# A change to a kernel

A Trainium2 kernel in raw Bass. Each change is traced through the code before it is run; then its result is given, and at the end why.

## The inputs

The reference program's inputs, by name, type and shape:

~~~text
x: float32 [32, 32, 512]
ctx_768: float32 [32, 257, 384]
mask_BxS2_bf1: bool [32, 257]
L0_xattn_Wq: float32 [512, 512]
L0_xattn_Wk: float32 [384, 512]
L0_xattn_Wv: float32 [384, 512]
L0_xattn_Wo: float32 [512, 512]
L0_attn_Wq: float32 [512, 512]
L0_attn_Wk: float32 [512, 512]
L0_attn_Wv: float32 [512, 512]
L0_attn_Wo: float32 [512, 512]
L0_attn_bo: float32 [512]
L0_ffn_n1_w: float32 [512]
L0_ffn_qkv_w: float32 [1536, 512]
L0_ffn_o_w: float32 [512, 512]
L0_ffn_n2_w: float32 [512]
L0_ffn_gate_w: float32 [8, 512]
L0_ffn_up_w: float32 [2048, 512]
L0_ffn_down_w: float32 [512, 2048]
~~~

## The kernel

This version passes the check below. Parts that the changes do not touch are left out, as marked.

~~~python
from contextlib import ExitStack
import concourse.bass as bass
from concourse import mybir
F32 = mybir.dt.float32
F32R = mybir.dt.float32r
U8 = mybir.dt.uint8
ALU = mybir.AluOpType
ACT = mybir.ActivationFunctionType
AX = mybir.AxisListType
P = 128
D = 512
KC = D // P
CC = 3
HD = 32
SEQ = 32
NB = 32
KEYS = 257
MAIN = KEYS - 1
PAIRS = NB // 2
TILES = NB * SEQ // P
HALVES = 2
HT = TILES // HALVES
HALF = HT * P
HPAIRS = PAIRS // HALVES
NE = 8
SCALE = float(HD) ** -0.5
BIG = 1.0e38
LN_EPS = 1e-5
RMS_EPS = 1e-6
DEN_EPS = 1e-8
TOPK_EPS = 1e-9
CREDIT = 1
UNITS = ["x_wo", "a_v", "a_k", "a_q", "a_wo", "f_v", "f_k", "f_q", "f_wo",
         "up0", "up1", "down0", "down1", "up2", "up3", "down2", "down3"]
NU = len(UNITS)
RING = 3
USE_WO = (0, 16, 32)
USE_V = (4, 20)
USE_KQ = (8, 24)
USE_UP = (36, 44)
USES = 52 // 2
AT_USES = (3, 2)
FREES = 36 // 2
class Chain:
    def __init__(self, eng, sem):
        self.eng, self.sem, self.base, self.n = eng, sem, 0, 0
    def step(self, ins):
        ins.then_inc(self.sem, 1)
        self.n += 1
    def wait(self):
        self.eng.wait_ge(self.sem, self.base + self.n)
    def enter(self, i, per):
        self.before, self.per = self.base + self.n, per
        self.base, self.n = self.before + per * i, 0
    def leave(self, count):
        assert self.n == self.per, self.n
        self.base, self.n = self.before + self.per * count, 0
def wait(eng, sem, value):
    if not isinstance(value, int) or value > 0:
        eng.wait_ge(sem, value)
def stand_alone(eng, passed):
    eng.sem_inc(passed, 1)
def product(pe, out, left, right, first, last):
    pe.matmul(out, left[0], right[0], start=first, stop=False)
    pe.matmul(out, left[0], right[1], start=False, stop=False)
    return pe.matmul(out, left[1], right[0], start=False, stop=last)
class Shared:
    def __init__(self, nc, stack):
        self.raw = stack.enter_context(nc.sbuf_tensor("raw", [P, KC, D], F32))
        self.heads_raw = stack.enter_context(nc.sbuf_tensor("heads_raw", [P, KC, HALF], F32R))
        self.gate_raw = stack.enter_context(nc.sbuf_tensor("gate_raw", [P, KC, NE], F32))
        self.gate_s = [stack.enter_context(nc.sbuf_tensor(f"gate_{part}", [P, KC, P], F32R)) for part in ("hi", "lo")]
        self.rows = [stack.enter_context(nc.sbuf_tensor(name, [P, D], F32)) for name in ("n1_all", "n2_all", "bo_all")]
        self.causal = stack.enter_context(nc.sbuf_tensor("causal", [P, SEQ], F32))
        self.heads_out = [stack.enter_context(nc.semaphore(f"heads_out{i}")) for i in range(2)]
        self.const_in = stack.enter_context(nc.semaphore("const_in"))
        self.gate_step = stack.enter_context(nc.semaphore("gate_step"))
        self.causal_step = stack.enter_context(nc.semaphore("causal_step"))
        self.unit_in = [stack.enter_context(nc.semaphore(f"unit_in{i}")) for i in range(2)]
        self.heads_in = stack.enter_context(nc.semaphore("c_heads_in"))
def load_heads(sp, shared, heads_dram, h):
    sp.dma_start(shared.heads_raw[:].bitcast(F32).rearrange("p t d -> p (t d)").rearrange("p (q n) -> p q n", q=HPAIRS),
                 heads_dram.rearrange("(h q) p n -> h p q n", h=HALVES)[bass.ds(h, 1)]
                 .rearrange("o p q n -> (o p) q n")).then_inc(shared.heads_in, 16)
def build(nc, x, ctx_main, ctx_last, mask, wq, wk, wv, units, gate, n1, n2, bo, out):
    heads_dram = nc.dram_tensor("heads_scratch", (PAIRS, P, 256), F32, kind="Internal").ap()
    vlast_dram = nc.dram_tensor("vlast_scratch", (NB, 4, P), F32, kind="Internal").ap()
    with ExitStack() as stack:
        banks = {}
        for name in ("proj0", "proj1", "tr0", "tr1", "s0", "s1", "o0", "o1"):
            banks[name] = stack.enter_context(nc.psum_tensor(name, [P, 512], F32))
        ident = stack.enter_context(nc.sbuf_tensor("ident", [P, P], F32))
        shared = Shared(nc, stack)
        cross_attention(nc, banks, ident, shared, x, ctx_main, ctx_last, mask, wq, wk, wv,
                        heads_dram, vlast_dram, units, gate, n1, n2, bo)
        rest_of_layer(nc, banks, ident, shared, x, heads_dram, units, out)
def cross_attention(nc, banks, ident, shared, x, ctx_main, ctx_last, mask, wq, wk, wv,
# ... lines 98 to 100 left out
    with ExitStack() as stack:
        def sb(name, shape, dt=F32):
            return stack.enter_context(nc.sbuf_tensor(name, shape, dt))
        def sem(name):
            return stack.enter_context(nc.semaphore(name))
        def split_pair(name, shape):
            return sb(name + "_hi", shape, F32R), sb(name + "_lo", shape, F32R)
        proj = [banks["proj0"], banks["proj1"]]
# ... lines 109 to 123 left out
        v_sb = [sb(f"v_sb{i}", [P, 2, 2, D]) for i in range(2)]
# ... lines 125 to 132 left out
        q_sb = x_hat
        q_diag = split_pair("q_diag", [P, 16, P])
# ... lines 135 to 144 left out
        heads = sb("heads", [P, 8, HD])
        heads_t = [sb(f"heads_t{i}", [P, 8 * SEQ]) for i in range(2)]
        passed_pool, passed_dve, passed_sp = sem("passed_pool"), sem("passed_dve"), sem("passed_sp")
# ... lines 148 to 157 left out
        ctx_ready, mask_ready, k_last_ready = sem("ctx_ready"), sem("mask_ready"), sem("k_last_ready")
# ... lines 159 to 161 left out
        q_full, q_copied, qt_full, q_diag_ready = sem("q_full"), sem("q_copied"), sem("qt_full"), sem("q_diag_ready")
        qt_copied, q_hi_ready, k_hi_ready = sem("qt_copied"), sem("q_hi_ready"), sem("k_hi_ready")
        k_full = [sem(f"k_full{i}") for i in range(2)]
        k_done = [sem(f"k_done{i}") for i in range(2)]
        v_full = [sem(f"v_full{i}") for i in range(2)]
        v_done = [sem(f"v_done{i}") for i in range(2)]
# ... lines 168 to 175 left out
        def _(sp):
            def load_pair(t, par):
                q = 2 * t + par
                sp.dma_start(ctx_raw[par][:], ctx_main[bass.ds(q, 1)].rearrange("o p c n -> (o p) c n")
                             ).then_inc(ctx_in[par], 16)
            def load_mask(t, par):
                q = 2 * t + par
                sp.dma_start(mask_raw[par][:],
                             mask_pairs[bass.ds(q, 1)].rearrange("o b j -> (o b) j").unsqueeze(0)
                             .to_broadcast([P, 2, KEYS])).then_inc(mask_in[par], 16)
            def store_heads(t, par):
                q = 2 * t + par
                sp.wait_ge(heads_ready, q + 1)
                stand_alone(sp, passed_sp)
                sp.dma_start(heads_dram[bass.ds(q, 1)].rearrange("o p n -> (o p) n"), heads_t[par][:]
                             ).then_inc(heads_out[par], 16)
            sp.dma_start(last_raw[:], ctx_last).then_inc(last_in, 16)
            sp.dma_start(wk_raw[:], wk).then_inc(w_in[0], 16)
            load_mask(0, 0)
            load_pair(0, 0)
            sp.dma_start(x_raw[:], x_tiles[0]).then_inc(x_in, 16)
            sp.dma_start(wv_raw, wv).then_inc(w_in[1], 16)
            sp.dma_start(wq_raw[:], wq).then_inc(w_in[2], 16)
            load_mask(0, 1)
            sp.wait_ge(w_lo, 1)
            load_pair(0, 1)
            sp.wait_ge(last_v_done, 1)
            sp.dma_start(vlast_dram, v_last).then_inc(vlast_out, 16)
            sp.wait_ge(vlast_out, 16)
            for a in range(4):
                sp.dma_start(v_last_all[32 * a:32 * a + 32],
                             vlast_dram[:, a, :].unsqueeze(0).to_broadcast([SEQ, NB, P])
                             ).then_inc(vlast_in, 16)
            sp.dma_start(shared.gate_raw[:], gate).then_inc(shared.const_in, 16)
            for row, vector in zip(shared.rows, (n1, n2, bo)):
                sp.dma_start(row[:], vector.unsqueeze(0).to_broadcast([P, D])).then_inc(shared.const_in, 16)
            sp.wait_ge(w_lo, 4)
            for v in range(2):
                sp.dma_start(shared.raw[:, 2 * v:2 * v + 2, :], units[0, :, 2 * v:2 * v + 2, :]
                             ).then_inc(shared.unit_in[v], 16)
            with sp.Fori(0, TILES - 1) as t:
                sp.wait_ge(x_hat_ready, t + 1)
                stand_alone(sp, passed_sp)
                sp.dma_start(x_raw[:], x_tiles[bass.ds(t + 1, 1)].rearrange("o p d -> (o p) d")
                             ).then_inc(x_in, 16)
                for par in range(2):
                    sp.wait_ge(ctx_ready, 2 * t + par + 1)
                    stand_alone(sp, passed_sp)
                    load_pair(t + 1, par)
                    sp.wait_ge(mask_ready, 2 * t + par + 1)
                    stand_alone(sp, passed_sp)
                    load_mask(t + 1, par)
                    store_heads(t, par)
            for par in range(2):
                sp.wait_ge(heads_out[par], 16 * TILES // HALVES + CREDIT)
            load_heads(sp, shared, heads_dram, 0)
            for par in range(2):
                store_heads(TILES - 1, par)
        @block.gpsimd
        def _(pool):
            chain = Chain(pool, pool_step)
            pool.sem_inc(v_full[1], CREDIT)
            def bias_of_mask(t, par):
                q = 2 * t + par
                wait(pool, s_read, 8 * q - 8 + KC)
                pool.wait_ge(mask_in[par], 16 * t + 16)
                stand_alone(pool, passed_pool)
                pool.tensor_scalar(mask_bias[par][:], mask_raw[par][:], BIG, -BIG, ALU.mult, ALU.add
                                   ).then_inc(mask_ready, 1)
            def low_ctx(par):
                hi, lo = ctx_s[par]
                pool.tensor_tensor(lo[:], ctx_raw[par][:], hi[:].bitcast(F32), ALU.subtract
                                   ).then_inc(ctx_ready, 1)
            def split_ctx(t, par):
                q = 2 * t + par
                bias_of_mask(t, par)
                wait(pool, v_full[1], 2 * q - 2 + CREDIT)
                pool.wait_ge(ctx_in[par], 16 * t + 16)
                stand_alone(pool, passed_pool)
                chain.step(pool.tensor_scalar(ctx_s[par][0][:], ctx_raw[par][:], 1.0, None, ALU.mult))
                chain.wait()
                low_ctx(par)
            def root(t):
                pool.wait_ge(var_ready, t + 1)
                stand_alone(pool, passed_pool)
                chain.step(pool.tensor_scalar(var_eps[:], mean_var[:, 1:2], LN_EPS, None, ALU.add))
                chain.wait()
                pool.tensor_tensor(rstd[:], var_eps[:], minus_half[:], ALU.pow).then_inc(rstd_ready, 1)
            for part in last_s:
                pool.memset(part[:].bitcast(F32), 0.0).then_inc(last_zero, 1)
            chain.step(pool.memset(minus_half[:], -0.5))
            chain.step(pool.memset(ident[:], 0.0))
            chain.wait()
            pool.affine_select(out=ident[:], in_=ident[:], compare_op=ALU.not_equal, fill=1.0, base=0,
                               pattern=[[-1, P]], channel_multiplier=1).then_inc(ident_ready, 1)
            root(0)
            pool.wait_ge(first_hi, 1)
            low_ctx(0)
            bias_of_mask(0, 0)
            for part in q_diag:
                pool.memset(part[:].bitcast(F32), 0.0).then_inc(diag_zero, 1)
            for part in k_s:
                pool.memset(part[:, :, :, KEYS:].bitcast(F32), 0.0).then_inc(diag_zero, 1)
            for part in gate_s:
                pool.memset(part[:].bitcast(F32), 0.0).then_inc(gate_step, 1)
            pool.memset(shared.causal[:], 0.0).then_inc(shared.causal_step, 1)
            pool.wait_ge(shared.causal_step, 1)
            for b in range(4):
                rows = slice(32 * b, 32 * b + 32)
                pool.affine_select(out=shared.causal[rows, :], in_=shared.causal[rows, :], compare_op=ALU.is_ge,
                                   fill=-BIG, base=0, pattern=[[-1, SEQ]], channel_multiplier=1
                                   ).then_inc(shared.causal_step, 1)
                pool.wait_ge(shared.causal_step, b + 2)
            chain.enter(0, 3)
            with pool.Fori(0, TILES - 1) as t:
                chain.base = chain.before + 3 * t
                split_ctx(t, 1)
                root(t + 1)
                split_ctx(t + 1, 0)
            chain.leave(TILES - 1)
            split_ctx(TILES - 1, 1)
        @block.scalar
        def _(act):
            def high_k(t, par, j):
                q = 2 * t + par
                act.wait_ge(k_full[1], 2 * q + j + 1)
                act.activation(k_s[0][:, 2 * j + 1, :, 0:MAIN],
                               proj[1][:].rearrange("p (b n) -> p b n", b=2), ACT.Copy).then_inc(k_hi_ready, 1)
            def copy_v(t, par, j):
                q = 2 * t + par
                act.wait_ge(v_full[0], 2 * q + j + 1)
                act.activation(v_sb[par][:, j, 0, :], proj[0][:], ACT.Copy).then_inc(v_done[0], 1)
            def exps(t, par, b):
                q = 2 * t + par
                act.wait_ge(bias_ready, 2 * q + b + 1)
                for g in range(KC):
                    last = act.activation(probs[:, b, g, :], probs[:, b, g, :], ACT.Exp,
                                          bias=exp_bias[:, b, g:g + 1], scale=SCALE,
                                          accum_out=denom[:, b, g:g + 1])
                last.then_inc(exp_done, 1)
            def copy_pt(t, par, b):
                q = 2 * t + par
                act.wait_ge(pt_full[0], 2 * q + b + 1)
                act.activation(probs_t[:, b, 0].rearrange("p g n -> p (g n)"), tr[0][:], ACT.Copy
                               ).then_inc(pt_done[0], 1)
            def copy_xt(t):
                act.wait_ge(xt_full, t + 1)
                act.activation(x_t[0][:].rearrange("p c n -> p (c n)"), tr[0][:], ACT.Copy).then_inc(xt_hi, 1)
            def high_q(t):
                act.wait_ge(qt_full, t + 1)
                act.activation(q_sb[:], tr[0][:], ACT.Copy).then_inc(qt_copied, 1)
                act.wait_ge(qt_copied, t + 1)
                for a in range(4):
                    rows = slice(32 * a, 32 * a + 32)
                    last = act.activation(q_diag[0][rows, :, rows],
                                          q_sb[rows, :].rearrange("p (n i) -> p n i", i=SEQ), ACT.Copy)
                last.then_inc(q_hi_ready, 1)
            for n, (raw, parts) in enumerate(((wk_raw[:], wk_s), (wv_raw, wv_s), (wq_raw[:], wq_s))):
                act.wait_ge(w_in[n], 16)
                act.activation(parts[0][:], raw, ACT.Copy).then_inc(w_hi, 1)
                if n == 0:
                    act.wait_ge(last_in, 16)
                    act.wait_ge(last_zero, 2)
                    act.activation(last_s[0][:, :, 0:NB], last_raw[:], ACT.Copy).then_inc(w_hi, 1)
                    act.wait_ge(ctx_in[0], 16)
                    act.activation(ctx_s[0][0][:], ctx_raw[0][:], ACT.Copy).then_inc(first_hi, 1)
                if n == 1:
                    copy_xt(0)
# ... lines 344 to 353 left out
            act.wait_ge(gate_step, 2)
            act.activation(gate_s[0][:, :, 0:NE], shared.gate_raw[:], ACT.Copy).then_inc(gate_step, 1)
            def even_pair(t):
                exps(t, 0, 0)
                exps(t, 0, 1)
                high_k(t, 1, 0)
                high_k(t, 1, 1)
                copy_pt(t, 0, 0)
                copy_pt(t, 0, 1)
                copy_v(t, 1, 0)
                copy_v(t, 1, 1)
# ... lines 365 to 382 left out
        def _(dve):
            chain = Chain(dve, dve_step)
            def split_k(t, par, j):
                q = 2 * t + par
                dve.wait_ge(k_full[0], 2 * q + j + 1)
                bank = proj[0][:].rearrange("p (b n) -> p b n", b=2)
                hi, lo = (s[:, 2 * j, :, 0:MAIN] for s in k_s)
                chain.step(dve.tensor_copy(hi, bank))
                chain.wait()
                dve.tensor_tensor(lo, bank, hi.bitcast(F32), ALU.subtract).then_inc(k_done[0], 1)
            def low_k(t, par, j):
                q = 2 * t + par
                dve.wait_ge(k_hi_ready, 2 * q + j + 1)
                hi, lo = (s[:, 2 * j + 1, :, 0:MAIN] for s in k_s)
                dve.tensor_tensor(lo, proj[1][:].rearrange("p (b n) -> p b n", b=2), hi.bitcast(F32), ALU.subtract
                                  ).then_inc(k_done[1], 1)
            def last_key(t, par):
                q = 2 * t + par
                for part, of_all in zip(k_s, k_last):
                    dve.tensor_scalar(part[:, :, :, MAIN], of_all[:, :, bass.ds(2 * q, 2)].bitcast(F32), 1.0, None,
                                      ALU.mult).then_inc(k_last_ready, 1)
            def copy_v(t, par, j):
                q = 2 * t + par
                dve.wait_ge(v_full[1], 2 * q + j + 1 + CREDIT)
                dve.tensor_copy(v_sb[par][:, j, 1, :], proj[1][:]).then_inc(v_done[1], 1)
            def mask_max(t, par):
                q = 2 * t + par
                dve.wait_ge(mask_ready, q + 1)
                for b in range(2):
                    for g in range(KC):
                        dve.wait_ge(s_full, 8 * q + 4 * b + g + 1)
                        stand_alone(dve, passed_dve)
                        dve.tensor_tensor_reduce(
                            out=probs[:, b, g, :], in0=score_bank[g][:, 0:KEYS], in1=mask_bias[par][:, b, :],
                            scale=1.0, scalar=-3.0e38, op0=ALU.add, op1=ALU.max,
                            accum_out=row_max[:, b, g:g + 1]).then_inc(s_read, 1)
                    dve.wait_ge(s_read, 8 * q + 4 * b + 4 + KC)
                    dve.tensor_scalar(exp_bias[:, b, :], row_max[:, b, :], -SCALE, None, ALU.mult
                                      ).then_inc(bias_ready, 1)
            def copy_pt(t, par, b):
                q = 2 * t + par
                dve.wait_ge(pt_full[1], 2 * q + b + 1)
                dve.tensor_copy(probs_t[:, b, 1].rearrange("p g n -> p (g n)"), tr[1][:]).then_inc(pt_done[1], 1)
            def norm_stats(t):
                dve.wait_ge(x_in, 16 * t + 16)
                chain.step(dve.bn_stats(stats[:], x_raw[:]))
                chain.wait()
                stand_alone(dve, passed_dve)
                dve.bn_aggr(mean_var[:], stats[:]).then_inc(var_ready, 1)
            def norm_apply(t):
                dve.wait_ge(rstd_ready, t + 1)
                dve.tensor_scalar(x_hat[:], x_raw[:], mean_var[:, 0:1], rstd[:, 0:1], ALU.subtract, ALU.mult
                                  ).then_inc(x_hat_ready, 1)
            def low_xt(t):
                dve.wait_ge(xt_hi, t + 1)
                dve.tensor_tensor(x_t[1][:].rearrange("p c n -> p (c n)"), tr[0][:],
                                  x_t[0][:].rearrange("p c n -> p (c n)").bitcast(F32), ALU.subtract
                                  ).then_inc(xt_lo, 1)
            def copy_q_rows(t):
                dve.wait_ge(q_full, t + 1)
                dve.tensor_copy(q_sb[:], tr[1][:]).then_inc(q_copied, 1)
            def low_q(t, heads):
                dve.wait_ge(q_hi_ready, t + 1)
                for a in heads:
                    rows = slice(32 * a, 32 * a + 32)
                    last = dve.tensor_tensor(q_diag[1][rows, :, rows], q_sb[rows, :].rearrange("p (n i) -> p n i", i=SEQ),
                                             q_diag[0][rows, :, rows].bitcast(F32), ALU.subtract)
                last.then_inc(q_diag_ready, 1)
            def finish_heads(t, par):
                q = 2 * t + par
                dve.wait_ge(exp_done, 2 * q + 2)
                chain.step(dve.reciprocal(r_denom[:], denom[:].rearrange("p b g -> p (b g)")))
                chain.step(dve.tensor_tensor(
                    last_part[:], probs[:, :, :, MAIN].rearrange("p b g -> p (b g)").unsqueeze(2).to_broadcast([P, 8, HD]),
                    v_last_all[:, bass.ds(2 * q, 2), :].rearrange("p b (g d) -> p (b g) d", g=4), ALU.mult))
                chain.wait()
                dve.wait_ge(pv_full, 2 * q + 2)
                for b in range(2):
                    for a in range(4):
                        rows = slice(32 * a, 32 * a + 32)
                        part = dve.tensor_tensor(
                            heads[rows, 4 * b:4 * b + 4, :],
                            out_bank[b][rows, :].rearrange("p (g n) -> p g n", g=4)[:, :, rows],
                            last_part[rows, 4 * b:4 * b + 4, :], ALU.add)
                part.then_inc(pv_read, 1)
                dve.wait_ge(pv_read, q + 1 + CREDIT)
                chain.step(dve.tensor_tensor(heads[:], heads[:], r_denom[:].unsqueeze(2).to_broadcast([P, 8, HD]), ALU.mult))
                chain.wait()
                dve.wait_ge(heads_out[par], 16 * t + CREDIT)
                dve.transpose(heads_t[par][:], heads[:].rearrange("p n d -> p (n d)")).then_inc(heads_ready, 1)
            for par in range(2):
                dve.sem_inc(heads_out[par], CREDIT)
            dve.sem_inc(s_read, KC)
            for n, (raw, parts) in enumerate(((wk_raw[:], wk_s), (last_raw[:], last_s), (wv_raw, wv_s), (wq_raw[:], wq_s))):
# ... lines 477 to 480 left out
                if n == 1:
# ... lines 482 to 488 left out
                    chain.wait()
                    dve.tensor_tensor(k_last[1][:], bank, k_last[0][:].bitcast(F32), ALU.subtract
                                      ).then_inc(last_k_done, 1)
                    dve.wait_ge(last_k_done, 1)
                if n == 2:
                    low_xt(0)
            split_k(0, 0, 0)
            low_k(0, 0, 0)
            copy_q_rows(0)
            split_k(0, 0, 1)
            low_k(0, 0, 1)
            last_key(0, 0)
            dve.wait_ge(diag_zero, 4)
            low_q(0, (0, 1))
            low_q(0, (2, 3))
            copy_v(0, 0, 0)
            copy_v(0, 0, 1)
            dve.wait_ge(vlast_in, 64)
            dve.wait_ge(gate_step, 3)
            dve.tensor_tensor(gate_s[1][:, :, 0:NE], shared.gate_raw[:], gate_s[0][:, :, 0:NE].bitcast(F32), ALU.subtract
                              ).then_inc(gate_step, 1)
            def even_pair(t, more):
                mask_max(t, 0)
                split_k(t, 1, 0)
                low_k(t, 1, 0)
                if more:
                    norm_stats(t + 1)
                split_k(t, 1, 1)
                low_k(t, 1, 1)
                last_key(t, 1)
                copy_pt(t, 0, 0)
                copy_pt(t, 0, 1)
                if more:
                    norm_apply(t + 1)
                copy_v(t, 1, 0)
                finish_heads(t, 0)
                copy_v(t, 1, 1)
            chain.enter(0, 11)
            with dve.Fori(0, TILES - 1) as t:
                chain.base = chain.before + 11 * t
                even_pair(t, True)
                mask_max(t, 1)
                split_k(t + 1, 0, 0)
                low_xt(t + 1)
                low_k(t + 1, 0, 0)
                copy_q_rows(t + 1)
                split_k(t + 1, 0, 1)
                low_k(t + 1, 0, 1)
                last_key(t + 1, 0)
                copy_pt(t, 1, 0)
                low_q(t + 1, (0, 1))
                copy_pt(t, 1, 1)
                low_q(t + 1, (2, 3))
                copy_v(t + 1, 0, 0)
                finish_heads(t, 1)
                copy_v(t + 1, 0, 1)
            chain.leave(TILES - 1)
            even_pair(TILES - 1, False)
            mask_max(TILES - 1, 1)
            copy_pt(TILES - 1, 1, 0)
            copy_pt(TILES - 1, 1, 1)
            finish_heads(TILES - 1, 1)
        @block.tensor
        def _(pe):
            def keys(t, par, j, on=(0, 1)):
                q = 2 * t + par
                pe.wait_ge(ctx_ready, q + 1)
                if True:
                    for bank in on:
                        g = 2 * j + bank
                        if j == 0:
                            wait(pe, v_done[bank], 2 * q)
                        else:
                            pe.wait_ge(k_done[bank], 2 * q + 1)
                        for c in range(CC):
                            last = product(pe, proj[bank][:], [w[:, c, g * P:(g + 1) * P] for w in wk_s],
                                           [s[:, c, :] for s in ctx_s[par]], c == 0, c == CC - 1)
                        last.then_inc(k_full[bank], 1)
            def values(t, par, b, on=(0, 1)):
                q = 2 * t + par
                for bank in on:
                    if b == 0:
                        pe.wait_ge(k_done[bank], 2 * q + 2)
                    else:
                        pe.wait_ge(v_done[bank], 2 * q + 1)
                    at = slice(MAIN * b + P * bank, MAIN * b + P * bank + P)
                    for c in range(CC):
                        last = product(pe, proj[bank][:], [s[:, c, at] for s in ctx_s[par]],
                                       [w[:, c, :] for w in wv_s], c == 0, c == CC - 1)
                    last.then_inc(v_full[bank], 1)
            def scores(t, par):
                q = 2 * t + par
                for bank in range(2):
                    pe.wait_ge(k_done[bank], 2 * q + 2)
                pe.wait_ge(k_last_ready, 2 * q + 2)
                pe.wait_ge(q_diag_ready, 2 * t + 2)
                for b in range(2):
                    for g in range(KC):
                        pe.wait_ge(s_read, 8 * q + 4 * b + g + 1)
                        product(pe, score_bank[g][:, 0:KEYS + 1], [s[:, 4 * g + 2 * par + b, :] for s in q_diag],
                                [s[:, g, b, :] for s in k_s], True, True).then_inc(s_full, 1)
            def transpose_x(t):
                pe.wait_ge(x_hat_ready, t + 1)
                if not isinstance(t, int):
                    pe.wait_ge(s_read, 16 * t + KC - 1)
                for c in range(KC):
                    last = pe.transpose(tr[0][:, c * P:(c + 1) * P], x_hat[:, c * P:(c + 1) * P], ident[:])
                last.then_inc(xt_full, 1)
            def queries(t):
                pe.wait_ge(xt_lo, t + 1)
                if not isinstance(t, int):
                    pe.wait_ge(s_read, 16 * t + KC)
                for c in range(KC):
                    last = product(pe, tr[1][:], [s[:, c, :] for s in x_t], [w[:, c, :] for w in wq_s],
                                   c == 0, c == KC - 1)
                last.then_inc(q_full, 1)
            def transpose_q(t):
                pe.wait_ge(q_copied, t + 1)
                for g in range(KC):
                    last = pe.transpose(tr[0][:, g * P:(g + 1) * P], q_sb[:, g * P:(g + 1) * P], ident[:])
                last.then_inc(qt_full, 1)
            def transpose_probs(t, par, b):
                q = 2 * t + par
                if b == 0:
                    pe.wait_ge(s_read, 8 * q + 8 + KC)
                pe.wait_ge(exp_done, 2 * q + b + 1)
                for c in range(2):
                    pe.wait_ge(pt_done[c], 2 * q + b + CREDIT)
                    for g in range(KC):
                        last = pe.transpose(tr[c][:, g * P:(g + 1) * P], probs[:, b, g, c * P:(c + 1) * P], ident[:])
                    last.then_inc(pt_full[c], 1)
            def attend(t, par):
                q = 2 * t + par
                for bank in range(2):
                    pe.wait_ge(v_done[bank], 2 * q + 2)
                pe.wait_ge(pv_read, q + CREDIT)
                for b in range(2):
# ... lines 626 to 657 left out
            def even_pair(t):
                scores(t, 0)
                keys(t, 1, 0)
                keys(t, 1, 1)
                transpose_probs(t, 0, 0)
                values(t, 1, 0, (0,))
                transpose_probs(t, 0, 1)
                values(t, 1, 0, (1,))
                attend(t, 0)
                values(t, 1, 1)
# ... lines 668 to 691 left out
def rest_of_layer(nc, banks, ident, shared, x, heads_dram, units, out):
    x_halves = x.rearrange("(h t p) d -> h p t d", h=HALVES, p=P)
    out_halves = out.rearrange("(h t p) d -> h p t d", h=HALVES, p=P)
    with ExitStack() as stack:
        def sb(name, shape, dt=F32):
            return stack.enter_context(nc.sbuf_tensor(name, shape, dt))
        def sem(name):
            return stack.enter_context(nc.semaphore(name))
        def split_pair(name, shape):
            return sb(name + "_hi", shape, F32R), sb(name + "_lo", shape, F32R)
        proj = [banks["proj0"], banks["proj1"]]
# ... lines 703 to 738 left out
        passed_pool, passed_dve, passed_pe = sem("c_passed_pool"), sem("c_passed_dve"), sem("c_passed_pe")
# ... lines 740 to 762 left out
        def proj_full(n, h):
            return p_full[n % 2], USES * h + n // 2 + 1 + CREDIT
        def proj_free(n, h):
            return p_free[n % 2], FREES * h + n // 2 + CREDIT
        def unit_used(u, h):
            if u < 0:
                return ((down_half, 2 * h + CREDIT), (down_full, 8 * h + CREDIT), (p_full[1], USES * h + CREDIT))[u + RING]
            last_use = {0: 3, 1: 7, 2: 14, 3: 15, 4: 19, 5: 23, 6: 30, 7: 31, 8: 35, 9: 39, 10: 43, 13: 47, 14: 51}
            if u in last_use:
                return proj_full(last_use[u], h)
            if u in (11, 15):
                return down_half, 2 * h + (1 if u == 11 else 2) + CREDIT
            return down_full, 8 * h + (4 if u == 12 else 8) + CREDIT
        halves = (slice(0, HALF // 2), slice(HALF // 2, HALF))
        heads_raw = shared.heads_raw[:].bitcast(F32).rearrange("p t d -> p (t d)")
        def low_part(h, layer, m, part=1):
            if m == 2:
                return heads_lo_pool, 2 * h + layer + 1
            return heads_lo, 12 * h + HT + 4 * layer + (m + 1 if m < 2 else 3 + part)
        def at_bank(m, part):
            return 0 if part == 1 else m % 2
        block = stack.enter_context(nc.Block())
        @block.sync
        def _(sp):
            def load_unit(h, u):
                for v in range(2):
                    wait(sp, unit_ready, 2 * (NU * h + u) + v - 1)
                    sp.dma_start(unit_raw[v], units[u, :, 2 * v:2 * v + 2, :]).then_inc(unit_in[v], 16)
            def half(h):
                for u in range(2, NU):
                    load_unit(h, u)
            def store(h, t):
                sp.wait_ge(final, 4 * h + t + 1)
                stand_alone(sp, passed_sp)
                sp.dma_start(out_halves[bass.ds(h, 1), :, t, :].rearrange("o p d -> (o p) d"), y[:, t, :]
                             ).then_inc(stored, 16)
            def load_x(h, t):
                sp.dma_start(res[:, t, :], x_halves[bass.ds(h, 1), :, t, :].rearrange("o p d -> (o p) d")
                             ).then_inc(x_in[t], 16)
            for t in range(HT):
                load_x(0, t)
            load_unit(0, 1)
            with sp.Fori(0, HALVES - 1) as h:
                half(h)
                load_unit(h + 1, 0)
                sp.wait_ge(p_full[1], USES * (h + 1) + CREDIT)
                for par in range(2):
                    sp.wait_ge(shared.heads_out[par], 16 * TILES + CREDIT)
                load_heads(sp, shared, heads_dram, h + 1)
                load_unit(h + 1, 1)
                for t in range(HT):
                    store(h, t)
                    load_x(h + 1, t)
            half(HALVES - 1)
            for t in range(HT):
                store(HALVES - 1, t)
            sp.wait_ge(stored, 16 * HT * HALVES + CREDIT)
        @block.gpsimd
        def _(pool):
            chain = Chain(pool, pool_step)
            def low_unit(h, u, vs=(0, 1)):
                hi, lo = unit_s[u % RING]
                for v in vs:
                    pool.wait_ge(unit_hi, 2 * (NU * h + u) + v + 1)
                    stand_alone(pool, passed_pool)
                    at = slice(2 * v, 2 * v + 2)
                    pool.tensor_tensor(lo[:, at, :], unit_raw[v], hi[:, at, :].bitcast(F32), ALU.subtract
                                       ).then_inc(unit_ready, 1)
            def low_heads(h, layer):
                pool.wait_ge(heads_whole, 2 * h + layer + 1)
                stand_alone(pool, passed_pool)
                pool.tensor_tensor(heads_s[1][:, 2, :], act_buf[1][:], heads_s[0][:, 2, :].bitcast(F32),
                                   ALU.subtract).then_inc(heads_lo_pool, 1)
            def root_var(h, stage, t):
                pool.wait_ge(var_ready, 8 * h + 4 * stage + t + 1)
                stand_alone(pool, passed_pool)
                chain.step(pool.tensor_scalar(root_in[:, 0, t:t + 1], mean_var[:, t, 1:2], LN_EPS, None, ALU.add))
                chain.wait()
                pool.tensor_tensor(rstd[:, 0, t:t + 1], root_in[:, 0, t:t + 1], minus_half[:], ALU.pow
                                   ).then_inc(rstd_ready, 1)
            def root_square(h, stage, t):
                pool.wait_ge(square_ready, 8 * h + 4 * (stage - 1) + t + 1 + CREDIT)
                stand_alone(pool, passed_pool)
                chain.step(pool.tensor_scalar(root_in[:, 1, t:t + 1], square_sum[:, t:t + 1], 1.0 / D, RMS_EPS,
                                              ALU.mult, ALU.add))
                chain.wait()
                pool.tensor_tensor(rstd[:, 1, t:t + 1], root_in[:, 1, t:t + 1], minus_half[:], ALU.pow
                                   ).then_inc(rms_ready, 1)
# ... lines 851 to 891 left out
        def _(act):
            def high_unit(h, u, vs=(0, 1)):
                if vs[0] == 0:
                    act.wait_ge(*unit_used(u - RING, h))
                for v in vs:
                    act.wait_ge(unit_in[v], 16 * (NU * h + u + 1))
                    act.activation(unit_s[u % RING][0][:, 2 * v:2 * v + 2, :], unit_raw[v], ACT.Copy
                                   ).then_inc(unit_hi, 1)
            def high_xt(h, stage, t):
                n = 4 * stage + t
                act.wait_ge(t_full[n % 2], 6 * h + n // 2 + 1)
                act.activation(xt_s[0][:, :, t * P:(t + 1) * P],
                               tr[n % 2][:].rearrange("p (c n) -> p c n", c=KC), ACT.Copy).then_inc(t_hi, 1)
            def copy_v(h, layer, t):
                n = USE_V[layer] + t
                act.wait_ge(*proj_full(n, h))
                act.activation(v_tok[:, t, :], proj[n % 2][:], ACT.Copy).then_inc(p_free[n % 2], 1)
            def copy_k(h, layer, m):
                act.wait_ge(*proj_full(USE_KQ[layer] + 2 * m, h))
                for a in range(4):
                    rows = slice(32 * a, 32 * a + 32)
                    last = act.activation(k_diag[m % 2][rows, :, rows],
                                          proj[0][rows, :].rearrange("p (n j) -> p n j", j=SEQ), ACT.Copy)
                last.then_inc(p_free[0], 1)
            def copy_q(h, layer, m):
                act.wait_ge(*proj_full(USE_KQ[layer] + 2 * m + 1, h))
                act.activation(q_t[m % 2][:], proj[1][:], ACT.Copy).then_inc(p_free[1], 1)
            def copy_pt(h, layer, m):
                act.wait_ge(transposed, 8 * h + 4 * layer + m + 1)
                for b in (0, 1):
                    rows = slice(32 * b, 32 * b + 32)
                    last = act.activation(pt_diag[m % 2][rows, :, rows], pr_t[rows], ACT.Copy)
                last.then_inc(pt_low, 1)
            def exp(h, layer, m):
                act.wait_ge(shifted, 8 * h + 4 * layer + m + 1)
                act.activation(pr[:], pr[:], ACT.Exp, scale=SCALE).then_inc(exp_ready, 1)
            def high_heads(h, layer, m, part=None):
                at = slice(0, HALF) if part is None else halves[part]
                bank = at_bank(m, part)
                act.wait_ge(at_full[bank], AT_USES[bank] * (2 * h + layer) + (3 if part == 1 else m // 2 + 1))
                act.activation(heads_s[0][:, m, at], out_bank[bank][:, at], ACT.Copy).then_inc(heads_hi, 1)
            def square(h, stage, t):
                if stage == 1:
                    act.wait_ge(y_ready, 4 * h + t + 1)
                else:
                    act.wait_ge(p_free[t % 2], FREES * h + (USE_WO[2] + t) // 2 + 1 + CREDIT)
                act.wait_ge(square_ready, 8 * h + 4 * (stage - 1) + t + CREDIT)
                act.activation(act_buf[0][:], y[:, t, :], ACT.Square, accum_out=square_sum[:, t:t + 1]
                               ).then_inc(square_ready, 1)
            def attention(h, layer):
# ... lines 942 to 958 left out
                high_heads(h, layer, 2)
                act.activation(act_buf[1][:], out_bank[0][:], ACT.Copy).then_inc(heads_whole, 1)
                copy_pt(h, layer, 3)
                high_unit(h, ahead + 1, (0,))
# ... lines 963 to 965 left out
            with act.Fori(0, HALVES) as h:
                high_unit(h, 0)
                act.wait_ge(heads_in, 16 * h + 16)
                act.activation(heads_s[0][:].rearrange("p g (n i) -> p g n i", i=SEQ),
                               heads_raw.rearrange("p (n g i) -> p g n i", g=4, i=SEQ),
                               ACT.Copy).then_inc(heads_hi, 1)
                high_unit(h, 1)
                high_xt(h, 0, 0)
# ... lines 974 to 1007 left out
                for f in range(2):
                    for j in range(9):
# ... lines 1010 to 1016 left out
                        if f == 0 and j == 0:
                            act.wait_ge(gate_full, h + 1)
                            act.activation(logits[:], gate_bank[0:NE, :], ACT.Copy).then_inc(logits_ready, 1)
                        if j:
                            act.wait_ge(silu_ready, 16 * h + 8 * f + j + CREDIT)
# ... lines 1022 to 1034 left out
        def _(dve):
            chain = Chain(dve, dve_step)
            def low_xt(h, stage, t):
                n = 4 * stage + t
                at = slice(t * P, (t + 1) * P)
                dve.wait_ge(t_hi, 12 * h + n + 1)
                dve.tensor_tensor(xt_s[1][:, :, at], tr[n % 2][:].rearrange("p (c n) -> p c n", c=KC),
                                  xt_s[0][:, :, at].bitcast(F32), ALU.subtract).then_inc(t_free[n % 2], 1)
            def low_raw_heads(h, t):
                dve.wait_ge(heads_hi, 11 * h + 1)
                at = slice(t * P, (t + 1) * P)
                dve.tensor_tensor(heads_s[1][:, :, at].rearrange("p g (n i) -> p g n i", i=SEQ),
                                  heads_raw.rearrange("p (n g i) -> p g n i", g=4, i=SEQ)[:, :, 4 * t:4 * t + 4],
                                  heads_s[0][:, :, at].rearrange("p g (n i) -> p g n i", i=SEQ).bitcast(F32),
                                  ALU.subtract).then_inc(heads_lo, 1)
            def low_heads(h, layer, m, part=None):
                count, at = (m + 1, slice(0, HALF)) if part is None else (4 + part, halves[part])
                dve.wait_ge(heads_hi, 11 * h + 1 + 5 * layer + count)
                dve.tensor_tensor(heads_s[1][:, m, at], out_bank[at_bank(m, part)][:, at], heads_s[0][:, m, at].bitcast(F32),
                                  ALU.subtract).then_inc(heads_lo, 1)
            def add_res(h, stage, t):
                n = USE_WO[stage] + t
                row = y[:, t, :] if stage == 2 else res[:, t, :]
                dve.wait_ge(*proj_full(n, h))
                if stage == 0:
                    dve.wait_ge(x_in[t], 16 * h + 16)
                dve.tensor_tensor(row, proj[n % 2][:], row, ALU.add).then_inc(p_free[n % 2], 1)
                if stage < 2:
                    dve.wait_ge(p_free[n % 2], FREES * h + n // 2 + 1 + CREDIT)
# ... lines 1064 to 1067 left out
            def x_hat_free(h, stage, t):
                if t >= 2:
                    dve.wait_ge(t_full[t % 2], 6 * h + (4 * stage + t) // 2)
            def layer_norm(h, stage, t):
                dve.wait_ge(rstd_ready, 8 * h + 4 * stage + t + 1)
                if stage == 0:
                    x_hat_free(h, 0, t)
                    dve.tensor_scalar(x_hat[t % 2][:], res[:, t, :], mean_var[:, t, 0:1], rstd[:, 0, t:t + 1],
                                      ALU.subtract, ALU.mult).then_inc(x_hat_ready, 1)
                else:
                    dve.tensor_scalar(y[:, t, :], res[:, t, :], mean_var[:, t, 0:1], rstd[:, 0, t:t + 1],
                                      ALU.subtract, ALU.mult).then_inc(y_ready, 1)
            def rms_norm(h, stage, t):
                dve.wait_ge(rms_ready, 8 * h + 4 * (stage - 1) + t + 1)
                x_hat_free(h, stage, t)
                dve.scalar_tensor_tensor(x_hat[t % 2][:], y[:, t, :], rstd[:, 1, t:t + 1],
                                         (n1_all if stage == 1 else n2_all)[:], ALU.mult, ALU.mult
                                         ).then_inc(x_hat_ready, 1)
            def softmax(h, layer, m):
                n = 4 * layer + m
                bank = score_bank[n % 2][:].rearrange("p (n j) -> p n j", j=SEQ)
                dve.wait_ge(sc_full[n % 2], 4 * h + n // 2 + 1)
                if layer == 1:
                    chain.step(dve.tensor_tensor(masked[:], bank, causal[:].unsqueeze(1).to_broadcast([P, 16, SEQ]), ALU.add))
                    chain.wait()
                    bank = masked[:]
                chain.step(dve.tensor_reduce(row_max[:], bank, AX.X, ALU.max))
                chain.wait()
                dve.tensor_tensor(pr[:], bank, row_max[:].unsqueeze(2).to_broadcast([P, 16, SEQ]), ALU.subtract
                                  ).then_inc(shifted, 1)
# ... lines 1098 to 1129 left out
            def gate_top(h):
                dve.wait_ge(gate_t_full, h + 1)
                stand_alone(dve, passed_dve)
                for t in range(HT):
                    chain.step(dve.max(top[:, t, :], gate_t_bank[:, t * NE:(t + 1) * NE]))
                chain.wait()
                chain.step(dve.tensor_copy(g_small[:, 0, :], top[:, :, 0]))
                chain.wait()
                dve.tensor_tensor(top[:], top[:], g_small[:, 0, :].unsqueeze(2).to_broadcast([P, HT, NE]),
                                  ALU.subtract).then_inc(top_ready, 1)
            def gate_weight(h):
                dve.wait_ge(top_exp, h + 1)
# ... lines 1142 to 1153 left out
            def silu(h, f, j):
                k = 8 * f + j
                dve.wait_ge(tanh_ready, 16 * h + k + 1)
                n = USE_UP[f] + j
                dve.scalar_tensor_tensor(act_buf[j % 2][:], act_buf[j % 2][:], 1.0, proj[n % 2][:], ALU.add, ALU.mult
                                         ).then_inc(silu_ready, 1)
            def low_h(h, f, j):
                k = 8 * f + j
                dve.wait_ge(h_hi, 16 * h + k + 1)
                dve.scalar_tensor_tensor(h_s[1][:, j, :], act_buf[j % 2][:], 0.5, h_s[0][:, j, :].bitcast(F32),
                                         ALU.mult, ALU.subtract).then_inc(h_lo, 1)
            def add_down(h, f, t):
                dve.wait_ge(down_full, 8 * h + 4 * f + t + 1 + CREDIT)
                dve.scalar_tensor_tensor(y[:, t, :], down_bank[t][:], weight[:, t:t + 1], y[:, t, :],
                                         ALU.mult, ALU.add).then_inc(down_read, 1)
# ... lines 1169 to 1259 left out
            def transpose_x(h, stage, t):
                n = 4 * stage + t
                pe.wait_ge(x_hat_ready, 12 * h + n + 1)
                pe.wait_ge(t_free[n % 2], 6 * h + n // 2 + CREDIT)
                for c in range(KC):
                    last = pe.transpose(tr[n % 2][:, c * P:(c + 1) * P], x_hat[n % 2][:, c * P:(c + 1) * P], ident[:])
                last.then_inc(t_full[n % 2], 1)
            def values(h, layer, t):
                n = USE_V[layer] + t
                u = (1, 5)[layer]
                if t == 0:
                    pe.wait_ge(unit_ready, 2 * NU * h + 2 * u + 2)
                pe.wait_ge(t_free[t % 2], 6 * h + (4 * layer + t) // 2 + 1 + CREDIT)
                pe.wait_ge(*proj_free(n, h))
                for c in range(KC):
                    last = product(pe, proj[n % 2][:], [s[:, c, t * P:(t + 1) * P] for s in xt_s],
                                   [s[:, c, :] for s in unit_s[u % RING]], c == 0, c == KC - 1)
                last.then_inc(p_full[n % 2], 1)
# ... lines 1278 to 1291 left out
            def keys(h, layer, m):
                features(h, (2, 6)[layer], USE_KQ[layer] + 2 * m, m)
            def queries(h, layer, m):
                features(h, (3, 7)[layer], USE_KQ[layer] + 2 * m + 1, m)
# ... lines 1296 to 1349 left out
            def gate_logits(h):
                pe.wait_ge(shifted, 8 * h + 8)
                for c in range(KC):
                    last = product(pe, gate_bank[:], [s[:, c, :] for s in gate_s], [s[:, c, :] for s in xt_s],
                                   c == 0, c == KC - 1)
                last.then_inc(gate_full, 1)
            def gate_transpose(h):
                pe.wait_ge(logits_ready, h + 1)
                stand_alone(pe, passed_pe)
                for t in range(HT):
                    last = pe.transpose(gate_t_bank[:, t * NE:(t + 1) * NE], logits[:, t * P:(t + 1) * P],
                                        ident[0:NE, 0:NE])
                last.then_inc(gate_t_full, 1)
# ... lines 1363 to 1429 left out
_INPUTS = ["x", "ctx_main", "ctx_last", "mask", "wq", "wk", "wv", "units", "gate", "n1", "n2", "bo"]
def kernel(**inputs):
# ... lines 1432 to 1435 left out
    def by_rows(w):
        return np.ascontiguousarray(w.reshape(-1, P, w.shape[1]).transpose(1, 0, 2))
# ... lines 1438 to 1459 left out
    for name in _INPUTS:
        named[f"in_{name}"] = np.ascontiguousarray(arrays[name])
        args.append(nc.dram_tensor(f"in_{name}", named[f"in_{name}"].shape,
                                   mybir.dt.from_np(named[f"in_{name}"].dtype), kind="ExternalInput").ap())
    args.append(nc.dram_tensor("out", (NB * SEQ, D), F32, kind="ExternalOutput").ap())
# ... lines 1465 to 1468 left out
~~~

## The check

Each version is built for the chip and then run in the instruction-level simulator with its race detector on. The run must end, and the outputs must be finite and agree with the reference within bounds. A version can fail by a data race, a semaphore race, a deadlock, NaN or inf, wrong values, a read of memory that it has not written, or a refusal by the build. The simulator fills memory that was never written with NaN and refuses most reads of bytes that still belong to an earlier tile.

## Change 1, to the kernel above

~~~diff
--- before.py
+++ after.py
@@ -261,6 +261,14 @@
                 chain.step(pool.tensor_scalar(var_eps[:], mean_var[:, 1:2], LN_EPS, None, ALU.add))
                 chain.wait()
                 pool.tensor_tensor(rstd[:], var_eps[:], minus_half[:], ALU.pow).then_inc(rstd_ready, 1)
+            def low_q(t):
+                pool.wait_ge(q_hi_ready, t + 1)
+                stand_alone(pool, passed_pool)
+                for a in range(4):
+                    rows = slice(32 * a, 32 * a + 32)
+                    pool.tensor_tensor(q_diag[1][rows, :, rows], q_sb[rows, :].rearrange("p (n i) -> p n i", i=SEQ),
+                                       q_diag[0][rows, :, rows].bitcast(F32), ALU.subtract).then_inc(q_diag_ready, 1)
+                    pool.wait_ge(q_diag_ready, 4 * t + a + 1)
             for part in last_s:
                 pool.memset(part[:].bitcast(F32), 0.0).then_inc(last_zero, 1)
             chain.step(pool.memset(minus_half[:], -0.5))
@@ -286,14 +294,16 @@
                                    fill=-BIG, base=0, pattern=[[-1, SEQ]], channel_multiplier=1
                                    ).then_inc(shared.causal_step, 1)
                 pool.wait_ge(shared.causal_step, b + 2)
+            low_q(0)
+            split_ctx(0, 1)
             chain.enter(0, 3)
             with pool.Fori(0, TILES - 1) as t:
                 chain.base = chain.before + 3 * t
-                split_ctx(t, 1)
                 root(t + 1)
                 split_ctx(t + 1, 0)
+                split_ctx(t + 1, 1)
+                low_q(t + 1)
             chain.leave(TILES - 1)
-            split_ctx(TILES - 1, 1)
         @block.scalar
         def _(act):
             def high_k(t, par, j):
@@ -303,8 +313,9 @@
                                proj[1][:].rearrange("p (b n) -> p b n", b=2), ACT.Copy).then_inc(k_hi_ready, 1)
             def copy_v(t, par, j):
                 q = 2 * t + par
-                act.wait_ge(v_full[0], 2 * q + j + 1)
-                act.activation(v_sb[par][:, j, 0, :], proj[0][:], ACT.Copy).then_inc(v_done[0], 1)
+                for bank in range(j + 1):
+                    act.wait_ge(v_full[bank], 2 * q + j + 1 + CREDIT * bank)
+                    act.activation(v_sb[par][:, j, bank, :], proj[bank][:], ACT.Copy).then_inc(v_done[bank], 1)
             def exps(t, par, b):
                 q = 2 * t + par
                 act.wait_ge(bias_ready, 2 * q + b + 1)
@@ -401,10 +412,10 @@
                 for part, of_all in zip(k_s, k_last):
                     dve.tensor_scalar(part[:, :, :, MAIN], of_all[:, :, bass.ds(2 * q, 2)].bitcast(F32), 1.0, None,
                                       ALU.mult).then_inc(k_last_ready, 1)
-            def copy_v(t, par, j):
-                q = 2 * t + par
-                dve.wait_ge(v_full[1], 2 * q + j + 1 + CREDIT)
-                dve.tensor_copy(v_sb[par][:, j, 1, :], proj[1][:]).then_inc(v_done[1], 1)
+            def copy_v(t, par):
+                q = 2 * t + par
+                dve.wait_ge(v_full[1], 2 * q + 1 + CREDIT)
+                dve.tensor_copy(v_sb[par][:, 0, 1, :], proj[1][:]).then_inc(v_done[1], 1)
             def mask_max(t, par):
                 q = 2 * t + par
                 dve.wait_ge(mask_ready, q + 1)
@@ -431,6 +442,7 @@
                 dve.bn_aggr(mean_var[:], stats[:]).then_inc(var_ready, 1)
             def norm_apply(t):
                 dve.wait_ge(rstd_ready, t + 1)
+                wait(dve, q_diag_ready, 4 * t)
                 dve.tensor_scalar(x_hat[:], x_raw[:], mean_var[:, 0:1], rstd[:, 0:1], ALU.subtract, ALU.mult
                                   ).then_inc(x_hat_ready, 1)
             def low_xt(t):
@@ -441,13 +453,6 @@
             def copy_q_rows(t):
                 dve.wait_ge(q_full, t + 1)
                 dve.tensor_copy(q_sb[:], tr[1][:]).then_inc(q_copied, 1)
-            def low_q(t, heads):
-                dve.wait_ge(q_hi_ready, t + 1)
-                for a in heads:
-                    rows = slice(32 * a, 32 * a + 32)
-                    last = dve.tensor_tensor(q_diag[1][rows, :, rows], q_sb[rows, :].rearrange("p (n i) -> p n i", i=SEQ),
-                                             q_diag[0][rows, :, rows].bitcast(F32), ALU.subtract)
-                last.then_inc(q_diag_ready, 1)
             def finish_heads(t, par):
                 q = 2 * t + par
                 dve.wait_ge(exp_done, 2 * q + 2)
@@ -499,10 +504,7 @@
             low_k(0, 0, 1)
             last_key(0, 0)
             dve.wait_ge(diag_zero, 4)
-            low_q(0, (0, 1))
-            low_q(0, (2, 3))
-            copy_v(0, 0, 0)
-            copy_v(0, 0, 1)
+            copy_v(0, 0)
             dve.wait_ge(vlast_in, 64)
             dve.wait_ge(gate_step, 3)
             dve.tensor_tensor(gate_s[1][:, :, 0:NE], shared.gate_raw[:], gate_s[0][:, :, 0:NE].bitcast(F32), ALU.subtract
@@ -520,9 +522,8 @@
                 copy_pt(t, 0, 1)
                 if more:
                     norm_apply(t + 1)
-                copy_v(t, 1, 0)
+                copy_v(t, 1)
                 finish_heads(t, 0)
-                copy_v(t, 1, 1)
             chain.enter(0, 11)
             with dve.Fori(0, TILES - 1) as t:
                 chain.base = chain.before + 11 * t
@@ -536,12 +537,9 @@
                 low_k(t + 1, 0, 1)
                 last_key(t + 1, 0)
                 copy_pt(t, 1, 0)
-                low_q(t + 1, (0, 1))
                 copy_pt(t, 1, 1)
-                low_q(t + 1, (2, 3))
-                copy_v(t + 1, 0, 0)
+                copy_v(t + 1, 0)
                 finish_heads(t, 1)
-                copy_v(t + 1, 0, 1)
             chain.leave(TILES - 1)
             even_pair(TILES - 1, False)
             mask_max(TILES - 1, 1)
@@ -581,7 +579,7 @@
                 for bank in range(2):
                     pe.wait_ge(k_done[bank], 2 * q + 2)
                 pe.wait_ge(k_last_ready, 2 * q + 2)
-                pe.wait_ge(q_diag_ready, 2 * t + 2)
+                pe.wait_ge(q_diag_ready, 4 * t + 4)
                 for b in range(2):
                     for g in range(KC):
                         pe.wait_ge(s_read, 8 * q + 4 * b + g + 1)
~~~

### Trace

1. Hunks in order.
 - Pool gains `low_q(t)`: reads `q_sb`, `q_diag[0]`; writes `q_diag[1]`; one increment of `q_diag_ready` per 32-row block.
 - Pool order: `low_q(0)`, `split_ctx(0, 1)` before the loop; the trip is `root(t+1)`, `split_ctx(t+1,0)`, `split_ctx(t+1,1)`, `low_q(t+1)`; the trailing split goes.
 - Scalar `copy_v`: at j=1 also copies `proj[1]` and increments `v_done[1]`.
 - Vector `copy_v`: only the first `proj[1]` copy. `norm_apply` gains `wait(dve, q_diag_ready, 4 * t)`. Vector `low_q` and its calls go.
 - Tensor `scores`: threshold becomes `4 * t + 4`.

2. Counts of `q_diag_ready`. `low_q(0)` raises 1..4, with own waits `4 * t + a + 1` = 1, 2, 3, 4. `low_q(3)` raises 13..16; `low_q(7)` raises 29..32. `scores(0,·)` waits 4, `scores(3,·)` 16, `scores(7,·)` 32. Only Pool increments it, and each increment is waited on before the next, so no value has two sources.

3. Chains. Pool per trip: `root` 1, two splits 1 each, total 3, equal to `chain.enter(0, 3)`. Before `enter` the steps are minus_half, ident, root(0), split_ctx(0,1) = 4; `before` takes `base + n`, so the extra one is included. Vector per trip: four `split_k` give 4, `norm_stats` 1, two `finish_heads` 6, total 11. The removed calls had no chain step.

4. Is `q_sb` overwritten while Pool reads it? `q_sb = x_hat`. Its next writer is `norm_apply(t+1)`, now behind `q_diag_ready >= 4(t+1)`, which is exactly the fourth block of `low_q(t)`. At t+1=1 that is 4, at 7 it is 28. `copy_q_rows(t+1)` and `high_q(t+1)` come later still, through `x_hat_ready`, `xt_full`, `xt_hi`, `xt_lo`, `q_full`. The wait also restores what the removed `q_hi_ready` wait gave Vector against Scalar's reads of `q_sb`. `high_q(t+1)` rewriting `q_diag[0]` is covered by the same path. For the prologue's t=0, the helper skips an integer 0.

5. Is `q_diag[1]` overwritten under `scores(t,1)`? `low_q(t+1)` needs `q_hi_ready >= t+2`; that follows `qt_full`, `q_copied`, then `copy_q_rows(t+1)`, which stands on Vector after `mask_max(t,1)`. The latter waited `s_full` up to all eight products of that pair. Ordered.

6. Zeroing. Previously Vector's `diag_zero` wait of 4 stood between the memsets and its `low_q`. Now Pool itself issued those memsets earlier. The write covers the same partitions as the memset, and the Trainium skill's GPSIMD page has each core serve its own 16 partitions of every instruction, one share after another; an instruction completes when all eight cores are done. So the completion of `low_q`'s blocks follows the memsets on the cores concerned. Tensor's read of the `k_s` padding used to be ordered through Vector's wait of 4 followed by `low_q`. Does that survive? The padding memsets span all 128 partitions, and after them Pool waits `causal_step >= 1` on a later full-partition memset, so every core has finished them; then comes `q_diag_ready`, which `scores` awaits. Scalar's wait ahead of its first `high_q` lies in omitted lines and is not needed for this order.

7. New Pool operands: `q_sb` and both `q_diag` parts are SBUF, each slice starts in the same quadrant, shapes are [32,16,32], output F32R as in `low_ctx`. Neither operand is PSUM. The blocks touch disjoint partitions.

8. `v_done[1]` with two incrementers. For pair q Vector's copy gives 2q+1. Tensor's second `values` on bank 1 waits `v_done[1] >= 2q + 1`; only then can `v_full[1]` reach 2q+2+CREDIT, which Scalar awaits before giving 2q+2. For q=0: 1 then 2; q=7: 15 then 16; q=15: 31 then 32. The next pair's keys wait 2q+2 on it before rewriting `proj[1]`. Increments and bank accesses are serial, so there is no bank collision between Scalar and Vector either. Slot `v_sb[par][:, 1, 1, :]` is the one Vector formerly filled; its old readers in `attend(q-2)` precede the `values` products in Tensor program order, and matmuls complete in that order. The CREDIT of `v_full[1]` is included by `CREDIT * bank`.

9. Moved `split_ctx(t+1,1)`. With q=2t+3 its waits are `s_read >= 16t+16+KC` (all of `mask_max(t,1)`, so `mask_bias[1]` is free) and `v_full[1] >= 4t+4+CREDIT` (last values of pair 2t+1, so `ctx_s[1]` is free). At t=0: 20 and 5; at t=6: 116 and 29. `split_ctx(0,1)` waits 4 and 1, both met by initial credits. Loads: `load_pair(t+1,1)` and its mask are issued in SP trip t, which needs only `ctx_ready` and `mask_ready` of 2t+2, and `heads_ready` 2t+1 before them. All come from earlier work.

10. Deadlock through Pool order? `low_q(0)` before `split_ctx(0,1)`: needs key work for pair 0 and the query path, whose `ctx_ready` 1 comes from `low_ctx(0)` and whose `rstd` comes from `root(0)`. `keys(0,1)` comes after `scores(0,0)`, so the delayed split blocks nothing earlier. In trip t, `root(t+1)` waits for `norm_stats(t+1)`, behind `low_k(t,1,0)`, hence `ctx_ready` 2t+2; that split was finished in the previous trip. `split_ctx(t+1,0)` needs pair 2t only. `split_ctx(t+1,1)` needs pair 2t+1's scores and values, whose inputs are already split. `scores(t+1,0)` needs `low_q(t+1)`, which waits on nothing from trip t+1's scores. `norm_apply(t+1)` needs `low_q(t)`, already issued ahead of `root(t+1)`. No cycle.

11. Deadlock through Scalar? In `even_pair`, `copy_v(t,1,1)` now waits for bank 1's second values, needing Vector's `copy_v(t,1)`. That stands before `finish_heads(t,0)` and waits only for `values(t,1,0,(1,))`. Tensor's intervening `attend(t,0)` needs `copy_pt` results, which Scalar and Vector issue earlier, and `pv_read` from the previous pair. In the prologue Vector's `copy_v(0,0)` stands before its `gate_step >= 3` wait, so Scalar can get past its values copy to the gate copy. Scalar's odd half and Tensor's odd half are partly omitted; the printed order on Vector shows no opposing wait.

12. Removed waits. Vector's wait for 2q+2 of `v_full[1]` protected only its own read. Shared banks `tr`: `scores(t+1)` still follows `high_q` via `q_hi_ready` and Pool.

13. Weighing: no fault found. The riskiest new access is Pool's read of `q_sb` against `norm_apply`, closed by `wait(dve, q_diag_ready, 4 * t)`. The remaining doubt is the omitted halves of the Scalar and Tensor programs and the memset order of step 6. The forecast is a pass.

Verdict before the run: it passes the check (chance of passing: 86 in 100).

### Result

The version passed the check.

## Why change 1 passed

A near version failed with a data race:

~~~text
RaceCondition: Serialization hazard (Pool instruction with Q7 core 0 reading SBUF partitions 32-47 then Pool instruction with Q7 core 2 reading SBUF partitions 32-47): the earlier instruction is Pool instruction #27 and engine Pool is only synchronized with Pool instructions through #25 when the current instruction issues; two Q7 cores both reading, or both writing, the same 16 SBUF partitions at the same time can corrupt data and hang the Pool engine (seen on trn2 hardware). Make the Pool engine wait for the earlier instruction's completion before it issues the current one.
Earlier instruction:
[cut]
~~~

From that version to this one (the hunks that bear on the fault; 5 others are left out):

~~~diff
--- before.py
+++ after.py
@@ -267,7 +267,7 @@
                 for a in range(4):
                     rows = slice(32 * a, 32 * a + 32)
-                    last = pool.tensor_tensor(q_diag[1][rows, :, rows], q_sb[rows, :].rearrange("p (n i) -> p n i", i=SEQ),
-                                              q_diag[0][rows, :, rows].bitcast(F32), ALU.subtract)
-                last.then_inc(q_diag_ready, 1)
+                    pool.tensor_tensor(q_diag[1][rows, :, rows], q_sb[rows, :].rearrange("p (n i) -> p n i", i=SEQ),
+                                       q_diag[0][rows, :, rows].bitcast(F32), ALU.subtract).then_inc(q_diag_ready, 1)
+                    pool.wait_ge(q_diag_ready, 4 * t + a + 1)
             for part in last_s:
                 pool.memset(part[:].bitcast(F32), 0.0).then_inc(last_zero, 1)
@@ -442,5 +443,5 @@
             def norm_apply(t):
                 dve.wait_ge(rstd_ready, t + 1)
-                wait(dve, q_diag_ready, t)
+                wait(dve, q_diag_ready, 4 * t)
                 dve.tensor_scalar(x_hat[:], x_raw[:], mean_var[:, 0:1], rstd[:, 0:1], ALU.subtract, ALU.mult
                                   ).then_inc(x_hat_ready, 1)
@@ -582,5 +580,5 @@
                     pe.wait_ge(k_done[bank], 2 * q + 2)
                 pe.wait_ge(k_last_ready, 2 * q + 2)
-                pe.wait_ge(q_diag_ready, t + 1)
+                pe.wait_ge(q_diag_ready, 4 * t + 4)
                 for b in range(2):
                     for g in range(KC):
~~~

The riskiest point is the four Pool subtractions of `low_q`, on 32-row blocks. Settled fact, and the message agrees: Q7 cores are counted from the operand's start partition. The block at 32 therefore has core 0 on partitions 32-47, where a full-height instruction has core 2.

The near version kept only `last.then_inc(q_diag_ready, 1)` and had no Pool wait. Its error, instruction #27 with Pool synchronized only through #25, fits block `a = 1`. The later full-height one is likely the mask `tensor_scalar` in `split_ctx(0, 1)`. That pairing is inferred, since the message is cut. Here each block increments, and `pool.wait_ge(q_diag_ready, 4 * t + a + 1)` holds Pool until it completes. The counts follow: `4 * t` in `norm_apply`, `4 * t + 4` in `scores`.

The old kernel did these blocks on Vector, where Q7 cores play no part.

The reverse neighbour, in-loop `low_ctx(1)` followed by `low_q(t + 1)`, is covered by the same wait. The block at 0 puts cores 0 and 1 on partitions 0-31, as a full-height instruction does, so it needs no wait before it. The block at 32 is issued only after the wait on the block at 0. By the Trainium skill's GPSIMD page an instruction completes only when all eight cores are done with it, and each core takes its instructions in order, so every core has then finished `low_ctx(1)`. The simulator accepted this order; it was not run on a chip.

The trace in hindsight. The forecast was right, but the trace never named the real hazard. Step 2 recorded the deciding waits, only as a count. Step 6 is false in "on the cores concerned": the block at 32 runs on core 0, the memset of 32-47 on core 2. The order holds through `causal_step >= 1`, which the same step uses for the padding. Step 7 stopped at "disjoint partitions" and did not compare cores with full-height neighbours. Step 9 is false in "needs only": SP also passes `x_hat_ready >= t + 1`, which is earlier work. The other counts recompute: 4 and 11 chain steps, 116 and 29, 31 then 32. Step 11 rested partly on left-out Scalar and Tensor lines. The pass settles its deadlock doubt for the simulator.

To carry over. When work moves to Pool in slices that start above partition 0, count Q7 cores from each slice's start and look for a completion wait or an explicit drain between it and any other Pool instruction with which it would have two different cores both reading, or both writing, the same 16 partitions.
